# A change to a kernel

A Trainium2 kernel in raw Bass. Each change is traced through the code before it is run; then its result is given, and at the end why.

## The inputs

From the reference program:

~~~python
kernel_name = 'mk_xattn_ffn_d2_seqx_r4_0c3b82'
~~~

The reference program's inputs, by name, type and shape:

~~~text
x: float32 [1, 2048, 256]
ctx_1024: float32 [1, 1601, 256]
mask_BxS2_bf1: bool [1, 1601]
L0_xattn_Wq: float32 [256, 256]
L0_xattn_bq: float32 [256]
L0_xattn_Wk: float32 [256, 256]
L0_xattn_bk: float32 [256]
L0_xattn_Wv: float32 [256, 256]
L0_xattn_bv: float32 [256]
L0_xattn_Wo: float32 [256, 256]
L0_xattn_bo: float32 [256]
L0_ffn_router_w: float32 [256, 8]
L0_ffn_router_b: float32 [8]
L0_ffn_w1: float32 [8, 256, 2048]
L0_ffn_w2: float32 [8, 1024, 256]
L1_xattn_Wq: float32 [256, 256]
L1_xattn_bq: float32 [256]
L1_xattn_Wk: float32 [256, 256]
L1_xattn_bk: float32 [256]
L1_xattn_Wv: float32 [256, 256]
L1_xattn_bv: float32 [256]
L1_xattn_Wo: float32 [256, 256]
L1_xattn_bo: float32 [256]
L1_ffn_W1: float32 [8, 256, 1024]
L1_ffn_b1: float32 [8, 1024]
L1_ffn_W2: float32 [8, 1024, 256]
L1_ffn_b2: float32 [8, 256]
L1_ffn_gate_W: float32 [256, 8]
L1_ffn_shared_W: float32 [256, 256]
L1_ffn_shared_b: float32 [256]
L1_ffn_gamma: float32 [256]
L1_ffn_beta: float32 [256]
~~~

## The kernel

This version passes the check below. Parts that the changes do not touch are left out, as marked.

~~~python
import concourse.bass as bass
from concourse import mybir
from contextlib import ExitStack
fp32 = mybir.dt.float32
bf16 = mybir.dt.bfloat16
i32 = mybir.dt.int32
u32 = mybir.dt.uint32
u8 = mybir.dt.uint8
ALU = mybir.AluOpType
ACT = mybir.ActivationFunctionType
AX = mybir.AxisListType
LN_EXP = "natural_log_exp_and_others"
P = 128
S = 2048
SK = 1601
D = 256
DC = D // P
H = 16
HD = D // H
E = 8
HID = 1024
MC = HID // P
EPS = 1e-5
FILL = -1e8
QC = 512
NCH = S // QC
TC = QC // P
NT = S // P
G = 4
# ... lines 30 to 36 stand in the diff
NB = len(QPART)
ROW_MASK = NB * HD
ROW_MAX = ROW_MASK + 3
ROWS_ALL = ROW_MAX + 3
# ... lines 41 to 49 stand in the diff
    return na, nt + nt % 2
STATS = TC + 6
class Buffers:
    pass
def build(nc, io, stop=99):
    b = Buffers()
    ctx = ExitStack()
    with ctx:
        def sb(name, shape, dt=fp32):
            return ctx.enter_context(nc.sbuf_tensor(name, shape, dt))
        layer_sems = []
        def sem(name):
            layer_sems.append(nc.alloc_semaphore(name=name))
            return layer_sems[-1]
        b.sem = sem
# ... lines 65 to 69 left out
        b.kconst = sb("kconst", [P, 2])
# ... lines 71 to 84 left out
        arena = sb("arena", [P, 36000])
        b.used = 0
        def carve(shape, dt=fp32, at=None):
            n = 1
            for s in shape[1:]:
                n *= s
            words = n if dt in (fp32, i32, u32) else (n + 1) // 2 if dt == bf16 else (n + 3) // 4
            start = b.used if at is None else at
            b.used = start + words
            assert b.used <= 36000, b.used
            v = arena[:shape[0], start:start + words]
            if dt != fp32:
                v = v.bitcast(dt)
            v = v[:, 0:n]
            if len(shape) == 3:
                v = v.rearrange("p (a b) -> p a b", a=shape[1])
            if len(shape) == 4:
                v = v.rearrange("p (a b c) -> p a b c", a=shape[1], b=shape[2])
# ... lines 103 to 108 stand in the diff
        b.slot = sb("slot", [P, 2 * NT], u32)
        b.gate = sb("gate", [P, 2, NT])
        b.texp = sb("texp", [P, 40], u32)
        b.qd = [nc.dram_tensor(f"q_parts{l}", (3, D, S), bf16, kind="Internal").ap() for l in range(2)]
        b.kd = [nc.dram_tensor(f"k_parts{l}", (3, D, SK), bf16, kind="Internal").ap() for l in range(2)]
        b.xs = [nc.dram_tensor(f"sorted_in{l}", (routing(l + 1)[1] * P, D), fp32, kind="Internal").ap()
                for l in range(2)]
        b.ys = [nc.dram_tensor(f"sorted_out{l}", (routing(l + 1)[1] * P, D), fp32, kind="Internal").ap()
                for l in range(2)]
        phases = [lambda: setup(nc, b, io)]
        for l in range(2):
# ... lines 120 to 132 left out
def dump(nc, b, io):
    s = b.sem("dump")
# ... lines 135 to 139 left out
def setup(nc, b, io):
    zeros = b.carve([P, 1024], at=0)
    loaded, cleared, zero, made = (b.sem(n) for n in ("su_loaded", "su_cleared", "su_zero", "su_made"))
    with nc.Block() as block:
        @block.sync
        def _(sp):
            loads = [(b.x[:, :, :], io["x"].rearrange("(t p) d -> p t d", p=P)),
                     (b.kconst[:, :], io["kconst"]), (b.tri[:, :], io["tri"])]
# ... lines 148 to 154 left out
            for dst, src in loads:
                sp.dma_start(dst, src).then_inc(loaded, 16)
            sp.wait_ge(zero, 1)
            n = 0
            for l in range(2):
                rows = b.xs[l].shape[0] // P
                flat = b.xs[l].rearrange("(p a) d -> p (a d)", p=P)
                for at in range(0, rows * D, 1024):
                    sp.dma_start(flat[:, at:at + 1024], zeros[:, :]).then_inc(cleared, 16)
                    n += 1
            sp.wait_ge(loaded, 16 * len(loads))
# ... lines 166 to 174 left out
                                   pattern=[[-1, P]], channel_multiplier=1).then_inc(made, 1)
            pool.wait_ge(made, 5)
        @block.vector
        def _(dve):
            dve.memset(zeros[:, :], 0.0).then_inc(zero, 1)
def keys_values(nc, b, io, l):
    b.used = 0
    b.ks = b.carve([P, H, SKP], bf16)
    b.v = b.carve([P, KT, H * 32])
    b.attn_at = b.used
    ctxT = b.carve([P, DC, SK])
# ... lines 186 to 192 stand in the diff
        "loaded", "prod", "evac", "chain", "ready", "stored", "placed", "vprod", "vevac", "vzero"))
    with nc.Block() as block:
        @block.sync
        def _(sp):
            sp.dma_start(ctxT, io["ctxT"].rearrange("(c p) n -> p c n", p=P)).then_inc(loaded, 16)
            sp.dma_start(mask8, io["mask"].to_broadcast([P, SK])).then_inc(loaded, 16)
            for m in range(DC):
                sp.wait_ge(ready, m + 1)
                sp.dma_start(b.kd[l][:, m * P:(m + 1) * P, :].rearrange("r p n -> p r n"),
                             parts[:, :, 0:SK]).then_inc(stored, 16)
                sp.wait_ge(stored, 16 * (m + 1))
            for r in range(NB):
                sp.dma_start(b.ks[r * HD:(r + 1) * HD, :, 0:SK],
                             b.kd[l][KPART[r]].rearrange("(h d) n -> d h n", d=HD)).then_inc(placed, 16)
            sp.wait_ge(placed, 16 * NB)
        @block.tensor
        def _(pe):
            pe.wait_ge(loaded, 32)
            u = 0
            for m in range(DC):
                for at, width in KCOLS:
                    if u >= 4:
                        pe.wait_ge(evac, u - 3)
                    for kk in range(DC):
                        mm = pe.matmul(b.bank[u % 4][:, 0:width], b.wk[:, l, kk, m * P:(m + 1) * P],
                                       ctxT[:, kk, at:at + width], start=(kk == 0), stop=(kk == DC - 1))
                    mm.then_inc(prod, 1)
                    u += 1
            for k in range(KT):
                if k >= 4:
                    pe.wait_ge(vevac, k - 3)
                for kk in range(DC):
                    mm = pe.matmul(b.bank[4 + k % 4][0:KROWS[k], 0:D], ctxT[:, kk, k * P:k * P + KROWS[k]],
                                   b.wv[:, l, kk, :], start=(kk == 0), stop=(kk == DC - 1))
                mm.then_inc(vprod, 1)
# ... lines 228 to 237 stand in the diff
            def link(ins):
                count[0] += 1
# ... lines 240 to 250 stand in the diff
            u = 0
            for m in range(DC):
                for at, width in KCOLS:
                    dve.wait_ge(prod, u + 1)
                    if l == 0:
                        ins = dve.tensor_scalar(kf[:, at:at + width], b.bank[u % 4][:, 0:width],
                                                b.bk[:, l, m:m + 1], None, ALU.add)
                    else:
                        ins = dve.scalar_tensor_tensor(out=kf[:, at:at + width], in0=b.bank[u % 4][:, 0:width],
                                                       scalar=b.bk[:, l, m:m + 1], in1=mask[:, at:at + width],
                                                       op0=ALU.add, op1=ALU.mult)
                    ins.then_inc(evac, 1)
                    u += 1
                dve.wait_ge(evac, u)
                if m >= 1:
                    dve.wait_ge(stored, 16 * m)
                src = kf
                for r in range(3):
                    ins = dve.tensor_copy(parts[:, r, 0:SK], src[:, :])
                    if r == 2:
                        ins.then_inc(ready, 1)
                    else:
# ... lines 273 to 278 stand in the diff
                dve.tensor_tensor(b.v[0:n, k, :].rearrange("p (h c) -> p h c", c=32)[:, :, 0:HD],
                                  b.bank[4 + k % 4][0:n, 0:D].rearrange("p (h c) -> p h c", c=HD),
                                  b.bv[0:n, l, :].rearrange("p (h c) -> p h c", c=HD),
                                  ALU.add).then_inc(vevac, 1)
            dve.wait_ge(vevac, KT)
def norm_vector(dve, b, c, s, xn, src=None):
    src = b.x if src is None else src
    for j in range(TC):
        dve.bn_stats(b.stats[:, j, :], src[:, bass.ds(c * TC + j, 1), :].rearrange("p a d -> p (a d)")
                     ).then_inc(s.stat, 1)
    dve.wait_ge(s.stat, c * STATS + TC)
    even, odd = b.stats[:, :, 0:3], b.stats[:, :, 3:6]
    dve.tensor_tensor(b.mv[:, :, 0], even[:, :, 1], odd[:, :, 1], ALU.add).then_inc(s.stat, 1)
    dve.tensor_tensor(b.mv[:, :, 1], even[:, :, 1], odd[:, :, 1], ALU.subtract).then_inc(s.stat, 1)
    dve.tensor_tensor(b.var[:, :], even[:, :, 2], odd[:, :, 2], ALU.add).then_inc(s.stat, 1)
# ... lines 294 to 297 left out
    dve.tensor_scalar(b.var[:, :], b.var[:, :], 1.0 / D, EPS, ALU.mult, ALU.add).then_inc(s.stat, 1)
    dve.wait_ge(s.stat, c * STATS + STATS)
    dve.tensor_tensor(b.var[:, :], b.var[:, :], b.mv[:, :, 1], ALU.add).then_inc(s.vare, 1)
# ... lines 301 to 305 left out
    dve.tensor_scalar(b.newt[:, :], b.newt[:, :], -0.5, 1.5, ALU.mult, ALU.add).then_inc(s.newton, 1)
# ... lines 307 to 312 left out
def norm_scalar(act, b, c, s):
    act.wait_ge(s.vare, c + 1)
    act.activation(b.rstd[:, :], b.var[:, :], ACT.Ln).then_inc(s.root, 1)
    act.wait_ge(s.root, 2 * c + 1)
    act.activation(b.rstd[:, :], b.rstd[:, :], ACT.Exp, scale=-0.5).then_inc(s.root, 1)
def norm_sems(b, n):
    s = Buffers()
    s.stat, s.vare, s.root, s.newton, s.normed = (b.sem(n + x) for x in (
        "stat", "vare", "root", "newton", "normed"))
    return s
def queries(nc, b, io, l):
# ... lines 324 to 330 left out
    turned, copied, prod, evac, chain, ready, stored = (b.sem(n + x) for x in (
        "turned", "copied", "prod", "evac", "chain", "ready", "stored"))
    with nc.Block() as block:
# ... lines 334 to 350 left out
        def _(pe):
            with pe.Fori(0, NCH) as c:
                pe.wait_ge(s.normed, TC * c + TC)
                for kk in range(DC):
                    for j in range(TC):
                        mm = pe.transpose(b.bank[kk][:, j * P:(j + 1) * P], xn[:, j, kk * P:(kk + 1) * P],
                                          b.ident[:, :])
                    mm.then_inc(turned, 1)
                pe.wait_ge(copied, DC * c + DC)
                for m in range(DC):
                    for kk in range(DC):
                        mm = pe.matmul(b.bank[2 + m][:, :], b.wq[:, l, kk, m * P:(m + 1) * P],
                                       b.xnT[:, kk, :], start=(kk == 0), stop=(kk == DC - 1))
                    mm.then_inc(prod, 1)
                pe.wait_ge(evac, DC * c + DC)
        @block.vector
        def _(dve):
            with dve.Fori(0, NCH) as c:
                norm_vector(dve, b, c, s, lambda j: xn[:, j, :])
                k = 0
                for m in range(DC):
                    dve.wait_ge(prod, DC * c + m + 1)
                    dve.tensor_scalar(qf[:, m, :], b.bank[2 + m][:, :], b.bq[:, l, m:m + 1], HD ** -0.5,
                                      ALU.add, ALU.mult).then_inc(evac, 1)
# ... lines 375 to 387 left out
                            dve.wait_ge(chain, 8 * c + k)
                            src = rest[:, :]
                    dve.wait_ge(ready, 2 * c + m + 1)
                assert k == 8
                dve.wait_ge(turned, DC * c + DC)
                dve.wait_ge(stored, 48 * c + 48)
def load_queries(sp, b, l, q, c, loaded):
    for r in range(NB):
        sp.dma_start(q[r * HD:(r + 1) * HD, :, :],
                     b.qd[l][QPART[r], :, bass.ds(c * QC, QC)].rearrange("(h d) q -> d h q", d=HD)
                     ).then_inc(loaded, 16)
# ... lines 399 to 412 stand in the diff
    f.acc_out, f.turned, f.recip, f.scaled, f.turned2, f.copied2, f.proj, f.added, f.resid = (
        b.sem(n + x) for x in ("acc_out", "turned", "recip", "scaled", "turned2", "copied2", "proj",
                               "added", "resid"))
    return f
def finish_tensor(pe, b, l, c, f, accs, att, attT):
    for t in range(TC):
        if t == 0:
            pe.wait_ge(f.acc_out, G * c + G)
        for g in range(G):
            mm = pe.transpose(b.bank[t][:, g * P:(g + 1) * P], accs[:, g, t * P:(t + 1) * P], b.ident[:, :])
        mm.then_inc(f.turned, 1)
    for t in range(TC):
# ... lines 425 to 428 left out
        for kk in range(DC):
            mm = pe.transpose(o[:, kk * P:(kk + 1) * P], att[:, t % 2, kk * P:(kk + 1) * P], b.ident[:, :])
        mm.then_inc(f.turned2, 1)
        pe.wait_ge(f.copied2, TC * c + t + 1)
        for kk in range(DC):
            mm = pe.matmul(o[:, D:2 * D], attT[:, t % 2, kk, :], b.wo[:, l, kk, :],
                           start=(kk == 0), stop=(kk == DC - 1))
        mm.then_inc(f.proj, 1)
def finish_vector(dve, b, l, c, f, rsum, att, attT, out):
    for t in range(TC):
        dve.wait_ge(f.turned, TC * c + t + 1)
        rows = b.bank[t][:, :].rearrange("p (h c) -> p h c", c=32)
        dve.reciprocal(rsum[:, t, :], rows[:, :, HD]).then_inc(f.recip, 1)
# ... lines 442 to 444 left out
        dve.tensor_tensor(att[:, t % 2, :].rearrange("p (h c) -> p h c", c=HD), rows[:, :, 0:HD],
                          rsum[:, t, :].rearrange("p (h a) -> p h a", a=1).to_broadcast([P, H, HD]),
# ... lines 447 to 450 left out
def end_vector(dve, c, f, valued):
    dve.wait_ge(f.resid, TC * c + TC)
    dve.wait_ge(valued, (c + 1) * G * KT)
def finish_tile(dve, b, l, c, f, t, att, attT, out):
# ... lines 455 to 462 left out
    dve.tensor_tensor(out[:, :], o[:, D:2 * D], b.bo[:, l, :], ALU.add).then_inc(f.added, 1)
    dve.wait_ge(f.added, TC * c + t + 1)
    row = b.x[:, bass.ds(c * TC + t, 1), :].rearrange("p a d -> p (a d)")
    dve.tensor_tensor(row, row, out[:, :], ALU.add).then_inc(f.resid, 1)
def attention0(nc, b, io):
    b.used = b.attn_at
    q = b.carve([P, H, QC], bf16)
    ring = b.carve([P, NW, QC])
    accs = b.carve([P, G, QC])
    rsum = b.carve([P, TC, H])
    att = b.carve([P, 2, D])
# ... lines 474 to 481 stand in the diff
        @block.sync
# ... lines 483 to 489 stand in the diff
        def _(pe):
            with pe.Fori(0, NCH) as c:
# ... lines 492 to 530 stand in the diff
        @block.scalar
        def _(act):
            act.preload_act_table_set(LN_EXP)
            with act.Fori(0, NCH) as c:
# ... lines 535 to 554 stand in the diff
def attention1(nc, b, io):
    b.used = b.attn_at
    q = b.carve([P, H, QC], bf16)
    ring = b.carve([P, NW, QC])
    accs = b.carve([P, G, QC])
    rsum = b.carve([P, TC, H])
    att = b.carve([P, 2, D])
    attT = b.carve([P, 2, DC, P])
    out = b.carve([P, D])
    mx2 = b.carve([P, HG * TC, 2])
    mx = b.carve([P, HG * TC])
    mparts = b.carve([P, P], bf16)
    mrows = b.carve([3 * HG * TC, P], bf16)
    n = "a1_"
    loaded, ones, zeroed, scored, exped, valued, mscored, mread, mchain, mcut, mturned, mcopied, placed = (
        b.sem(n + x) for x in ("loaded", "ones", "zeroed", "scored", "exped", "valued", "mscored", "mread", "mchain",
                               "mcut", "mturned", "mcopied", "placed"))
    f = finish_sems(b, n)
    NPV = G * KT
    MU = HG * TC
    MH = 2 * MU
    bT = b.bank[3][:, 0:P // 2].bitcast(bf16)
    with nc.Block() as block:
        @block.gpsimd
        def _(pool):
            pool.memset(mparts[:, :], 0.0).then_inc(zeroed, 1)
            pool.wait_ge(zeroed, 1)
            pool.memset(q[ROW_MASK:P, :, :], 1.0).then_inc(ones, 1)
        @block.sync
        def _(sp):
            def place_maxima(before):
                for g in range(G):
                    sp.wait_ge(mcopied, before * G + g + 1)
                    for r in range(3):
                        sp.dma_start(q[ROW_MAX + r:ROW_MAX + r + 1, g * HG:(g + 1) * HG, :]
# ... lines 590 to 592 left out
            load_queries(sp, b, 1, q, 0, loaded)
            with sp.Fori(1, NCH) as c:
                place_maxima(c - 1)
                sp.wait_ge(scored, c * UC)
                load_queries(sp, b, 1, q, c, loaded)
            place_maxima(NCH - 1)
            sp.wait_ge(placed, 48 * G * NCH)
            sp.wait_ge(loaded, 16 * NB * NCH)
        @block.tensor
        def _(pe):
            pe.wait_ge(ones, 1)
            with pe.Fori(0, NCH) as c:
                pe.wait_ge(loaded, 16 * NB * (c + 1))
                def max_half(g, m):
                    j, t = divmod(m // 2, TC)
                    h = g * HG + j
                    if m >= 2:
                        pe.wait_ge(mread, (c * G + g) * MH + m - 1)
                    elif m == 0 and g >= 1:
                        pe.wait_ge(mread, (c * G + g) * MH)
                        pe.wait_ge(mcopied, c * G + g)
                    lo = 3 + 2 * (m % 2)
                    for n, (at, width) in enumerate(KCOLS[2 * (m % 2):2 * (m % 2) + 2]):
                        mm = pe.matmul(b.bank[lo + n][:, 0:width], q[0:ROW_MAX, h, t * P:(t + 1) * P],
                                       b.ks[0:ROW_MAX, h, at:at + width], start=True, stop=True)
                    mm.then_inc(mscored, 1)
                def max_rows(g):
# ... lines 620 to 639 stand in the diff
                for g in range(G):
                    made = 0
                    for r in range(U):
                        i = g * U + r
                        scores(i)
                        if r % HG == 0 and i >= HG:
                            values(i // HG - 1)
                        if g < G - 1:
                            while made < MH * (r + 1) // (U - 4) and made < MH:
                                max_half(g + 1, made)
                                made += 1
                    if g < G - 1:
                        max_rows(g + 1)
                values(NPV - 1)
# ... lines 654 to 657 left out
        def _(dve):
            dve.wait_ge(zeroed, 1)
            with dve.Fori(0, NCH) as c:
                for g in range(G):
                    for m in range(MH):
# ... lines 663 to 666 left out
                        else:
                            src = b.banks56[:, 0:SK - 1024]
# ... lines 669 to 688 left out
                    if g >= 1:
                        dve.wait_ge(placed, 48 * (c * G + g))
                    dve.tensor_copy(mrows[:, :], bT[0:3 * MU, :]).then_inc(mcopied, 1)
                finish_vector(dve, b, 1, c, f, rsum, att, attT, out)
                end_vector(dve, c, f, valued)
                dve.wait_ge(placed, 48 * G * (c + 1))
        @block.scalar
        def _(act):
            act.preload_act_table_set(LN_EXP)
            with act.Fori(0, NCH) as c:
                def sums_out(g):
# ... lines 700 to 710 stand in the diff
                sums_out(G - 1)
                act.wait_ge(f.turned, TC * c + TC)
                act.wait_ge(valued, (c + 1) * NPV)
def tile_of(x, c, j):
    return x[:, bass.ds(c * TC + j, 1), :].rearrange("p a d -> p (a d)")
def route(nc, b, io, l):
    top = l + 1
    NA, T = routing(top)
    b.used = 0
    b.shared = b.carve([P, NT, D])
    b.expert_at = b.used
# ... lines 722 to 748 left out
    loaded, turned, copied, kept, prod, evac, chain, onehots, counted, shifted, exped, placed, sent, act_done = (
        b.sem(n + x) for x in ("loaded", "turned", "copied", "kept", "prod", "evac", "chain", "onehots",
                               "counted", "shifted", "exped", "placed", "sent", "act_done"))
    NL = 7 if l else 5
    with nc.Block() as block:
        @block.sync
        def _(sp):
            sp.dma_start(gate_w, io[f"gate{l}"].rearrange("(c p) e -> p c e", p=P)).then_inc(loaded, 16)
            sp.dma_start(iota_e, io["iota"][0:1, 0:E].to_broadcast([P, E])).then_inc(loaded, 16)
            sp.dma_start(iota_rows, io["iota"][1:2, 0:NA].to_broadcast([P, NA])).then_inc(loaded, 16)
            sp.dma_start(iota_t, io["iota"][0:1, 0:T].to_broadcast([P, T])).then_inc(loaded, 16)
            if l == 0:
                src = io["gate_bias"].rearrange("(a n) -> a n", a=1)
                for j in range(TC):
                    sp.dma_start(logit_bias[:, j * E:(j + 1) * E], src.to_broadcast([P, E])).then_inc(loaded, 16)
            else:
                sp.dma_start(shared_w, io["shared_w"].rearrange("(c p) n -> p c n", p=P)).then_inc(loaded, 16)
                sp.dma_start(shared_b, io["shared_b"].rearrange("(a n) -> a n", a=1).to_broadcast([P, D])
                             ).then_inc(loaded, 16)
            sp.wait_ge(loaded, 16 * (4 + (TC if l == 0 else 2)))
        NLOAD = 16 * (4 + (TC if l == 0 else 2))
        @block.scalar
        def _(act):
# ... lines 772 to 778 left out
            if l == 0:
                act.activation(expd[:, :, :], expd[:, :, :], ACT.Exp).then_inc(exped, 1)
            else:
                act.activation(expd[:, :, 0], expd[:, :, 0], ACT.Exp).then_inc(exped, 1)
# ... lines 783 to 785 left out
        def _(pe):
            pe.wait_ge(loaded, NLOAD)
            with pe.Fori(0, NCH) as c:
                pe.wait_ge(s.normed, TC * c + TC)
                for kk in range(DC):
                    for j in range(TC):
                        mm = pe.transpose(b.bank[kk][:, j * P:(j + 1) * P], xn[:, j, kk * P:(kk + 1) * P],
                                          b.ident[:, :])
                    mm.then_inc(turned, 1)
                pe.wait_ge(copied, DC * c + DC)
                for j in range(TC):
                    for kk in range(DC):
                        mm = pe.matmul(b.bank[2][:, j * E:(j + 1) * E], b.xnT[:, kk, j * P:(j + 1) * P],
                                       gate_w[:, kk, :], start=(kk == 0), stop=(kk == DC - 1))
                mm.then_inc(prod, 1)
                if l == 1:
                    for j in range(TC):
                        for kk in range(DC):
                            mm = pe.matmul(b.bank[3 + j][:, 0:D], b.xnT[:, kk, j * P:(j + 1) * P],
                                           shared_w[:, kk, :], start=(kk == 0), stop=(kk == DC - 1))
                        mm.then_inc(prod, 1)
# ... lines 807 to 823 left out
        def _(dve):
            dve.wait_ge(loaded, NLOAD)
            flat = logits.rearrange("p t e -> p (t e)")
            with dve.Fori(0, NCH) as c:
# ... lines 828 to 831 left out
                if l == 0:
                    dve.tensor_tensor(out, b.bank[2][:, 0:TC * E], logit_bias[:, :], ALU.add).then_inc(evac, 1)
                else:
                    dve.tensor_copy(out, b.bank[2][:, 0:TC * E]).then_inc(evac, 1)
                    for j in range(TC):
                        dve.wait_ge(prod, per * c + 2 + j)
                        dve.tensor_tensor(tile_of(b.shared, c, j), b.bank[3 + j][:, 0:D], shared_b[:, :],
                                          ALU.add).then_inc(evac, 1)
# ... lines 840 to 843 left out
            def link(ins):
                count[0] += 1
                ins.then_inc(chain, 1)
                dve.wait_ge(chain, count[0])
# ... lines 848 to 861 left out
            link(dve.tensor_copy(at_f[:, :, :], best_at[:, :, 0:top].rearrange("p t r -> p r t")))
# ... lines 863 to 866 left out
            dve.wait_ge(exped, 1)
            if l == 0:
                link(dve.tensor_reduce(b.gate[:, 1, :], expd[:, :, :], AX.X, ALU.add))
                link(dve.reciprocal(b.gate[:, 0, :], b.gate[:, 1, :]))
            else:
                link(dve.tensor_scalar(b.gate[:, 1, :], expd[:, :, 0], 1.0, None, ALU.add))
                link(dve.reciprocal(b.gate[:, 0, :], b.gate[:, 1, :]))
                link(dve.tensor_tensor(b.gate[:, 1, :], expd[:, :, 0], b.gate[:, 0, :], ALU.mult))
            dve.wait_ge(counted, 1)
            link(dve.tensor_copy(totals.rearrange("p a e -> p (a e)"), b.bank[1][:, 0:NA * E]))
            for e in range(E):
                dve.tensor_tensor_scan(upto[:, e, :], b.ones[:, 0:NA], totals[:, :, e], 0.0,
                                       ALU.mult, ALU.add).then_inc(chain, 1)
            count[0] += E
            dve.wait_ge(chain, count[0])
            link(dve.tensor_tensor(fills[:, :, :], upto[:, :, NA - 1:NA].to_broadcast([P, E, NA]),
                                   iota_rows.rearrange("p (a n) -> p a n", a=1).to_broadcast([P, E, NA]),
                                   ALU.is_gt))
            link(dve.tensor_reduce(tiles[:, :], fills[:, :, :], AX.X, ALU.add))
            link(dve.tensor_tensor_scan(ends[:, :], b.ones[:, 0:E], tiles[:, :], 0.0, ALU.mult, ALU.add))
            link(dve.tensor_tensor(base[:, :], ends[:, :], tiles[:, :], ALU.subtract))
            link(dve.tensor_scalar(base[:, :], base[:, :], float(P), None, ALU.mult))
            link(dve.tensor_tensor(place.rearrange("p a e -> p (a e)"), b.bank[0][:, 0:NA * E],
                                   totals.rearrange("p a e -> p (a e)"), ALU.subtract))
            link(dve.tensor_tensor(place[:, :, :], place[:, :, :], upto.rearrange("p e a -> p a e"), ALU.add))
            link(dve.tensor_tensor(place[:, :, :], place[:, :, :],
                                   base.rearrange("p (a e) -> p a e", a=1).to_broadcast([P, NA, E]), ALU.add))
            link(dve.tensor_tensor(place[:, :, :], place[:, :, :], onehot[:, :, :], ALU.mult))
            link(dve.tensor_reduce(place_f[:, :], place[:, :, :], AX.X, ALU.add))
            dve.tensor_copy(b.slot[:, 0:NA], place_f[:, :]).then_inc(placed, 1)
            link(dve.tensor_tensor(owner[:, :, :],
# ... lines 898 to 900 left out
            link(dve.tensor_reduce(owner_f[:, :], owner[:, :, :], AX.X, ALU.add))
            link(dve.tensor_scalar(b.texp[:, 0:T], owner_f[:, :], float(E - 1), None, ALU.min))
# ... lines 903 to 905 left out
def experts(nc, b, io, l):
    _, T = routing(l + 1)
# ... lines 908 to 910 left out
    w2 = [b.carve([P, MC, D]) for _ in range(2)]
    b1 = [b.carve([P, MC]) for _ in range(2)]
    b2 = [b.carve([1, D]) for _ in range(2)]
    xt = [b.carve([P, D]) for _ in range(2)]
    xT = [b.carve([P, DC, P]) for _ in range(2)]
    gated = [b.carve([P, HID]) for _ in range(2)]
    h = [b.carve([P, MC, P]) for _ in range(2)]
    y = [b.carve([P, D]) for _ in range(2)]
    now = b.carve([1, 2], u32)
    n = f"e{l}_"
    named, turned, turned_out, up, active, hidden, down, y_out = (
# ... lines 922 to 928 stand in the diff
        @block.gpsimd
        def _(pool):
            def name(t, k):
                pool.tensor_copy(now[0:1, k:k + 1], b.texp[0:1, bass.ds(t, 1)]).then_inc(named, 1)
            for k in range(2):
# ... lines 934 to 952 stand in the diff
            def store(t, k):
# ... lines 954 to 964 stand in the diff
                sp.wait_ge(stored[k], 16 * (T // 2))
        @block.tensor
        def _(pe):
            def turn(t, k, p):
                pe.wait_ge(rows_in[k], 16 * (p + 1))
                if not (isinstance(t, int) and t < 1):
                    pe.wait_ge(turned_out, t)
                for kk in range(DC):
                    mm = pe.transpose(TURN[:, kk * P:(kk + 1) * P], xt[k][:, kk * P:(kk + 1) * P], b.ident[:, :])
                mm.then_inc(turned, 1)
            def up_half(t, k, half):
                for part in range(2 - l):
                    bank = b.bank[half + 2 * part] if l == 0 else b.bank[2 * k + half]
                    for m in range(MC // 2):
                        for kk in range(DC):
                            at = part * HID + (half * MC // 2 + m) * P
                            mm = pe.matmul(bank[:, m * P:(m + 1) * P], w1[k][:, kk, at:at + P], xT[k][:, kk, :],
                                           start=(kk == 0), stop=(kk == DC - 1))
# ... lines 983 to 989 stand in the diff
                    if not (isinstance(t, int) and t < before):
                        pe.wait_ge(hidden, NH * (t - before + 1))
                    up_half(t, k, half)
            def fall(t, k, p):
                pe.wait_ge(down_in[k], 16 * ND * (p + 1))
                pe.wait_ge(hidden, NH * (t + 1))
                if not (isinstance(t, int) and t < 2):
                    pe.wait_ge(y_out, t - 1)
                out = b.bank[4 + k]
                for m in range(MC):
                    mm = pe.matmul(out[:, 0:D], h[k][:, m, :], w2[k][:, m, :], start=(m == 0),
                                   stop=(l == 0 and m == MC - 1))
                if l == 1:
                    mm = pe.matmul(out[:, 0:D], b.ones[0:1, :], b2[k], start=False, stop=True)
                mm.then_inc(down, 1)
            def pair(p):
                rise(2 * p + 1, 1, p)
                fall(2 * p, 0, p)
                rise(2 * p + 2, 0, p + 1)
                fall(2 * p + 1, 1, p)
            rise(0, 0, 0)
            pair(0)
            with pe.Fori(1, T // 2 - 1) as p:
                pair(p)
# ... lines 1014 to 1017 left out
        def _(act):
            def tile(p, k):
                t = 2 * p + k
                first = isinstance(p, int) and p == 0
                for half in range(NH):
                    act.wait_ge(up, NH * t + half + 1)
                    if l == 0:
                        if not first:
                            act.wait_ge(hidden, NH * (t - 1))
                        act.activation(gated[k][:, half * 512:(half + 1) * 512], b.bank[half][:, :],
                                       ACT.Silu).then_inc(active, 1)
# ... lines 1029 to 1035 stand in the diff
                                                 ACT.Gelu, bias=b1[k][:, at:at + 1])
                        ins.then_inc(hidden, 1)
            for k in range(2):
                tile(0, k)
            with act.Fori(1, T // 2) as p:
                for k in range(2):
                    tile(p, k)
        @block.vector
        def _(dve):
            def turn_out(t, k):
                dve.wait_ge(turned, t + 1)
                dve.tensor_copy(xT[k].rearrange("p a q -> p (a q)"), TURN[:, 0:D]).then_inc(turned_out, 1)
            def gate(t, k):
                for half in range(NH):
                    dve.wait_ge(active, NH * t + half + 1)
# ... lines 1051 to 1074 left out
def combine(nc, b, io, l):
    top = l + 1
    NA, _ = routing(top)
# ... lines 1078 to 1085 left out
    gathered, halved, mixes, loaded, scaled, summed, final, written = (b.sem(n + x) for x in (
        "gathered", "halved", "mixes", "loaded", "scaled", "summed", "final", "written"))
    with nc.Block() as block:
# ... lines 1089 to 1094 left out
        if l == 0:
            @block.vector
            def _(dve):
                dve.wait_ge(gathered, 16 * NA)
                for t in range(NT):
                    dve.scalar_tensor_tensor(out=b.x[:, t, :], in0=got[:, t, :], scalar=b.gate[:, 0, t:t + 1],
                                             in1=b.x[:, t, :], op0=ALU.mult, op1=ALU.add).then_inc(mixes, 1)
# ... lines 1102 to 1104 left out
        def _(sp):
            sp.dma_start(gamma, io["gamma"].rearrange("(a n) -> a n", a=1).to_broadcast([P, D])).then_inc(loaded, 16)
            sp.dma_start(beta, io["beta"].rearrange("(a n) -> a n", a=1).to_broadcast([P, D])).then_inc(loaded, 16)
# ... lines 1108 to 1116 left out
        def _(dve):
# ... lines 1118 to 1120 left out
            for t in range(NT):
                dve.scalar_tensor_tensor(out=mixed[:, t, :], in0=got[:, t, :], scalar=b.gate[:, 0, t:t + 1],
                                         in1=b.shared[:, t, :], op0=ALU.mult, op1=ALU.add).then_inc(mixes, 1)
            for t in range(NT):
                dve.wait_ge(mixes, NT + t)
                dve.scalar_tensor_tensor(out=mixed[:, t, :], in0=got[:, NT + t, :],
                                         scalar=b.gate[:, 1, t:t + 1], in1=mixed[:, t, :], op0=ALU.mult,
                                         op1=ALU.add).then_inc(mixes, 1)
            dve.wait_ge(mixes, 2 * NT)
            dve.wait_ge(loaded, 32)
            with dve.Fori(0, NCH) as c:
# ... lines 1132 to 1135 left out
                for j in range(TC):
                    dve.wait_ge(scaled, TC * c + j + 1)
                    dve.tensor_tensor(xn[:, j, :], xn[:, j, :], beta[:, :], ALU.add).then_inc(summed, 1)
                for j in range(TC):
                    dve.wait_ge(summed, TC * c + j + 1)
                    dve.tensor_tensor(tile_of(b.x, c, j), tile_of(b.x, c, j), xn[:, j, :],
                                      ALU.add).then_inc(final, 1)
def kernel(**inputs):
# ... lines 1144 to 1148 left out
    arrays = {"x": a["x"][0], "ctxT": a["ctx_1024"][0].T, "mask": a["mask_BxS2_bf1"].view(_np.uint8)}
# ... lines 1150 to 1163 left out
    kconst = _np.zeros((P, 2), _np.float32)
    rest = _np.float32(FILL)
    for r in range(3):
        part = (_np.array([rest]).view(_np.uint32) & _np.uint32(0xFFFF0000)).view(_np.float32)[0]
        rest = rest - part
        kconst[ROW_MASK + r] = (-part, part)
        kconst[ROW_MAX + r] = (0.0, -1.0)
    arrays["kconst"] = kconst
# ... lines 1172 to 1179 left out
~~~

## The check

Each version is built for the chip and then run in the instruction-level simulator with its race detector on. The run must end, and the outputs must be finite and agree with the reference within bounds. A version can fail by a data race, a semaphore race, a deadlock, NaN or inf, wrong values, a read of memory that it has not written, or a refusal by the build. The simulator fills memory that was never written with NaN and refuses most reads of bytes that still belong to an earlier tile.

## Change 1, to the kernel above

~~~diff
--- before.py
+++ after.py
@@ -30,7 +30,7 @@
 HG = H // G
 KT = (SK + P - 1) // P
 KROWS = [min(P, SK - P * k) for k in range(KT)]
-SKP = SK + 1
+SKP = KT * P
 KCOLS = [(n, min(512, SK - n)) for n in range(0, SK, 512)]
 QPART = [0, 0, 0, 1, 1, 2]
 KPART = [0, 1, 2, 0, 1, 0]
@@ -41,9 +41,10 @@
 U = HG * KT
 UC = G * U
 NW = 12
-NS0 = 6
+NS0 = 3
 NS1 = 3
-LAG = 3
+PC2 = UC // 2
+CLIP = 6
 def routing(top):
     na = NT * top
     nt = na + E - 1
@@ -103,6 +104,7 @@
             return v
         b.carve = carve
         psum = ctx.enter_context(nc.psum_tensor("psum", [P, 8 * 512], fp32))
+        b.psum = psum
         b.bank = [psum[:, 512 * i:512 * (i + 1)] for i in range(8)]
         b.banks34 = psum[:, 3 * 512:5 * 512]
         b.banks56 = psum[:, 5 * 512:7 * 512]
@@ -186,7 +188,7 @@
     kf = b.carve([P, SK])
     rest = b.carve([P, SK])
     parts = b.carve([P, 3, SKP], bf16)
-    mask = b.carve([P, SK])
+    mask = b.carve([P, SKP])
     mask8 = b.carve([P, SK], u8)
     n = f"kv{l}_"
     loaded, prod, evac, chain, ready, stored, placed, vprod, vevac, vzero = (b.sem(n + x) for x in (
@@ -228,10 +230,17 @@
         @block.gpsimd
         def _(pool):
             v4 = b.v.rearrange("p k (h c) -> p (k h) c", c=32)
-            pool.memset(v4[:, :, 16:32], 0.0).then_inc(vzero, 1)
+            full = (KT - 1) * H
+            pool.memset(v4[:, 0:full, 16:32], 0.0).then_inc(vzero, 1)
             pool.wait_ge(vzero, 1)
-            pool.memset(v4[:, :, 16:17], 1.0).then_inc(vzero, 1)
+            pool.memset(v4[:, full:KT * H, :], 0.0).then_inc(vzero, 1)
             pool.wait_ge(vzero, 2)
+            pool.memset(v4[:, 0:full, 16:17], 1.0).then_inc(vzero, 1)
+            pool.wait_ge(vzero, 3)
+            pool.memset(v4[0:KROWS[-1], full:KT * H, 16:17], 1.0).then_inc(vzero, 1)
+            pool.wait_ge(vzero, 4)
+            pool.memset(b.ks[0:ROW_MASK, :, SK:SKP], 0.0).then_inc(vzero, 1)
+            pool.wait_ge(vzero, 5)
         @block.vector
         def _(dve):
             count = [0]
@@ -240,11 +249,12 @@
                 ins.then_inc(chain, 1)
                 dve.wait_ge(chain, count[0])
             dve.wait_ge(loaded, 32)
-            link(dve.tensor_copy(mask[:, :], mask8[:, :]))
+            link(dve.memset(mask[:, SK:SKP], 0.0))
+            link(dve.tensor_copy(mask[:, 0:SK], mask8[:, :]))
             if l == 1:
                 rows = slice(ROW_MASK, P)
                 for h in range(H):
-                    dve.tensor_scalar(b.ks[rows, h, 0:SK], mask[rows, :], b.kconst[rows, 0:1],
+                    dve.tensor_scalar(b.ks[rows, h, :], mask[rows, :], b.kconst[rows, 0:1],
                                       b.kconst[rows, 1:2], ALU.mult, ALU.add).then_inc(chain, 1)
                 count[0] += H
                 dve.wait_ge(chain, count[0])
@@ -273,6 +283,7 @@
                         link(ins)
                         link(dve.tensor_tensor(rest[:, :], src[:, :], parts[:, r, 0:SK], ALU.subtract))
                         src = rest
+            dve.wait_ge(vzero, 2)
             for k in range(KT):
                 dve.wait_ge(vprod, k + 1)
                 n = KROWS[k]
@@ -399,14 +410,13 @@
 def key_tile(i):
     g, r = divmod(i, U)
     k, j = divmod(r, HG)
-    return g, k, j, KROWS[k]
-def value_product(pe, b, ring, t, c, g, k, acc, done):
-    n = KROWS[k]
+    return g, k, j
+def value_product(pe, b, ring, g, k, acc, done):
     for j in range(HG):
         h = g * HG + j
         i = (g * KT + k) * HG + j
-        mm = pe.matmul(acc[32 * j:32 * j + 32, :], b.v[0:n, k, 32 * h:32 * h + 32],
-                       ring[0:n, i % NW, :], start=(k == 0), stop=(k == KT - 1))
+        mm = pe.matmul(acc[32 * j:32 * j + 32, :], b.v[:, k, 32 * h:32 * h + 32],
+                       ring[:, i % NW, :], start=(k == 0), stop=(k == KT - 1))
     mm.then_inc(done, 1)
 def finish_sems(b, n):
     f = Buffers()
@@ -474,8 +484,8 @@
     attT = b.carve([P, 2, DC, P])
     out = b.carve([P, D])
     n = "a0_"
-    loaded, scored, clipped, logged, exped, weighted, valued = (b.sem(n + x) for x in (
-        "loaded", "scored", "clipped", "logged", "exped", "weighted", "valued"))
+    loaded, scored, clipped, clipped_act, logged, exped, weighted, valued = (b.sem(n + x) for x in (
+        "loaded", "scored", "clipped", "clipped_act", "logged", "exped", "weighted", "valued"))
     f = finish_sems(b, n)
     NPV = G * KT
     with nc.Block() as block:
@@ -483,7 +493,7 @@
         def _(sp):
             load_queries(sp, b, 0, q, 0, loaded)
             with sp.Fori(1, NCH) as c:
-                sp.wait_ge(scored, c * UC)
+                sp.wait_ge(scored, c * PC2)
                 load_queries(sp, b, 0, q, c, loaded)
             sp.wait_ge(loaded, 16 * NB * NCH)
         @block.tensor
@@ -492,39 +502,44 @@
                 pe.wait_ge(loaded, 16 * NB * (c + 1))
                 def values(v):
                     g, k = divmod(v, KT)
-                    pe.wait_ge(weighted, c * UC + HG * (v + 1))
+                    pe.wait_ge(weighted, c * PC2 + 2 * (v + 1))
                     if k == 0 and g >= 2:
                         pe.wait_ge(f.acc_out, G * c + g - 1)
-                    value_product(pe, b, ring, "", c, g, k, b.bank[6 + g % 2], valued)
-                for i in range(UC):
-                    g, k, j, rows = key_tile(i)
-                    if i % HG == 1 and i > 2 * HG:
-                        values(i // HG - 3 + 1)
+                    value_product(pe, b, ring, g, k, b.bank[6 + g % 2], valued)
+                for i in range(PC2):
                     if i >= NS0:
-                        pe.wait_ge(weighted, c * UC + i - NS0 + 1)
-                    pe.matmul(b.bank[i % NS0][0:rows, :], b.ks[0:ROW_MASK, g * HG + j, k * P:k * P + rows],
-                              q[0:ROW_MASK, g * HG + j, :], start=True, stop=True).then_inc(scored, 1)
+                        pe.wait_ge(weighted, c * PC2 + i - NS0 + 1)
+                    for u in (2 * i, 2 * i + 1):
+                        g, k, j = key_tile(u)
+                        mm = pe.matmul(b.bank[u % (2 * NS0)][:, :],
+                                       b.ks[0:ROW_MASK, g * HG + j, k * P:(k + 1) * P],
+                                       q[0:ROW_MASK, g * HG + j, :], start=True, stop=True)
+                    mm.then_inc(scored, 1)
+                    if i % 2 == 0 and i >= 4:
+                        values(i // 2 - 2)
                 for v in range(NPV - 2, NPV):
                     values(v)
                 finish_tensor(pe, b, 0, c, f, accs, att, attT)
                 pe.wait_ge(f.resid, TC * c + TC)
+        def pair(x, i, n):
+            return x[:, 1024 * (i % n):1024 * (i % n) + 1024]
+        rings = ring.rearrange("p a q -> p (a q)")
+        by_act = [i % CLIP == CLIP - 1 for i in range(PC2)]
         @block.vector
         def _(dve):
             with dve.Fori(0, NCH) as c:
-                for i in range(UC + LAG):
-                    if i < UC:
-                        _, _, _, rows = key_tile(i)
-                        dve.wait_ge(scored, c * UC + i + 1)
-                        if i >= NW:
-                            dve.wait_ge(valued, c * NPV + (i - NW) // HG + 1)
-                        dve.tensor_scalar(ring[0:rows, i % NW, :], b.bank[i % NS0][0:rows, :], 0.0, None,
+                for i in range(PC2 + 1):
+                    if i < PC2 and not by_act[i]:
+                        dve.wait_ge(scored, c * PC2 + i + 1)
+                        if i >= NW // 2:
+                            dve.wait_ge(valued, c * NPV + (i - NW // 2) // 2 + 1)
+                        dve.tensor_scalar(pair(rings, i, NW // 2), pair(b.psum, i, NS0), 0.0, None,
                                           ALU.min).then_inc(clipped, 1)
-                    if i >= LAG:
-                        o = i - LAG
-                        _, _, _, rows = key_tile(o)
-                        dve.wait_ge(exped, c * UC + o + 1)
-                        dve.scalar_tensor_tensor(out=ring[0:rows, o % NW, :], in0=b.bank[o % NS0][0:rows, :],
-                                                 scalar=1.0, in1=ring[0:rows, o % NW, :], op0=ALU.add,
+                    if i >= 1:
+                        o = i - 1
+                        dve.wait_ge(exped, c * PC2 + o + 1)
+                        dve.scalar_tensor_tensor(out=pair(rings, o, NW // 2), in0=pair(b.psum, o, NS0),
+                                                 scalar=1.0, in1=pair(rings, o, NW // 2), op0=ALU.add,
                                                  op1=ALU.max).then_inc(weighted, 1)
                 finish_vector(dve, b, 0, c, f, rsum, att, attT, out)
                 end_vector(dve, c, f, valued)
@@ -535,20 +550,22 @@
                 def sums_out(g):
                     act.wait_ge(valued, c * NPV + (g + 1) * KT)
                     act.activation(accs[:, g, :], b.bank[6 + g % 2][:, :], ACT.Copy).then_inc(f.acc_out, 1)
-                for i in range(UC + 1):
-                    if i < UC:
-                        _, _, _, rows = key_tile(i)
-                        act.wait_ge(clipped, c * UC + i + 1)
-                        act.activation(ring[0:rows, i % NW, :], ring[0:rows, i % NW, :], ACT.Ln,
-                                       bias=1.0, scale=-1.0).then_inc(logged, 1)
-                    if i >= 1:
-                        o = i - 1
-                        _, _, _, rows = key_tile(o)
-                        act.wait_ge(logged, c * UC + o + 1)
-                        act.activation(ring[0:rows, o % NW, :], ring[0:rows, o % NW, :], ACT.Exp,
-                                       scale=-1.0).then_inc(exped, 1)
-                    if i > U and i % U == 4 * HG:
-                        sums_out(i // U - 1)
+                for i in range(PC2):
+                    tile = pair(rings, i, NW // 2)
+                    if by_act[i]:
+                        act.wait_ge(scored, c * PC2 + i + 1)
+                        if i >= NW // 2:
+                            act.wait_ge(valued, c * NPV + (i - NW // 2) // 2 + 1)
+                        act.activation(tile, pair(b.psum, i, NS0), ACT.Relu, scale=-1.0).then_inc(clipped_act, 1)
+                        act.wait_ge(clipped_act, c * sum(by_act) + sum(by_act[:i + 1]))
+                    else:
+                        act.wait_ge(clipped, c * (PC2 - sum(by_act)) + i + 1 - sum(by_act[:i]))
+                    act.activation(tile, tile, ACT.Ln, bias=1.0,
+                                   scale=1.0 if by_act[i] else -1.0).then_inc(logged, 1)
+                    act.wait_ge(logged, c * PC2 + i + 1)
+                    act.activation(tile, tile, ACT.Exp, scale=-1.0).then_inc(exped, 1)
+                    if i > U // 2 and i % (U // 2) == 2 * HG:
+                        sums_out(i // (U // 2) - 1)
                 sums_out(G - 1)
                 act.wait_ge(f.turned, TC * c + TC)
                 act.wait_ge(valued, (c + 1) * NPV)
@@ -620,20 +637,20 @@
                     pe.wait_ge(mcut, c * G + g + 1)
                     pe.transpose(bT, mparts, b.identb[:, :]).then_inc(mturned, 1)
                 def scores(i):
-                    g, k, j, rows = key_tile(i)
+                    g, k, j = key_tile(i)
                     h = g * HG + j
                     if i % U == 0:
                         pe.wait_ge(placed, 48 * (c * G + g + 1))
                     if i >= NS1:
                         pe.wait_ge(exped, c * UC + i - NS1 + 1)
-                    pe.matmul(b.bank[i % NS1][0:rows, :], b.ks[0:ROWS_ALL, h, k * P:k * P + rows],
+                    pe.matmul(b.bank[i % NS1][:, :], b.ks[0:ROWS_ALL, h, k * P:(k + 1) * P],
                               q[0:ROWS_ALL, h, :], start=True, stop=True).then_inc(scored, 1)
                 def values(v):
                     g, k = divmod(v, KT)
                     pe.wait_ge(exped, c * UC + HG * (v + 1))
                     if k == 0 and g >= 1:
                         pe.wait_ge(f.acc_out, G * c + g)
-                    value_product(pe, b, ring, "", c, g, k, b.bank[7], valued)
+                    value_product(pe, b, ring, g, k, b.bank[7], valued)
                 for m in range(MH):
                     max_half(0, m)
                 max_rows(0)
@@ -700,11 +717,10 @@
                     act.wait_ge(valued, c * NPV + (g + 1) * KT)
                     act.activation(accs[:, g, :], b.bank[7][:, :], ACT.Copy).then_inc(f.acc_out, 1)
                 for i in range(UC):
-                    _, _, _, rows = key_tile(i)
                     act.wait_ge(scored, c * UC + i + 1)
                     if i >= NW:
                         act.wait_ge(valued, c * NPV + (i - NW) // HG + 1)
-                    act.activation(ring[0:rows, i % NW, :], b.bank[i % NS1][0:rows, :], ACT.Exp
+                    act.activation(ring[:, i % NW, :], b.bank[i % NS1][:, :], ACT.Exp
                                    ).then_inc(exped, 1)
                     if i > U and i % U == 3:
                         sums_out(i // U - 1)
@@ -922,7 +938,7 @@
         b.sem(n + x) for x in ("named", "turned", "turned_out", "up", "active", "hidden", "down", "y_out"))
     rows_in, up_in, down_in, stored = (
         [b.sem(f"{n}{x}{k}") for k in range(2)] for x in ("rows_in", "up_in", "down_in", "stored"))
-    ND = 1 + l
+    ND = 1 + 2 * l
     NH = 2
     TURN = b.bank[7]
     with nc.Block() as block:
@@ -934,19 +950,21 @@
                 name(k, k)
             with pool.Fori(0, T // 2 - 1) as p:
                 for k in range(2):
-                    pool.wait_ge(down_in[k], 16 * ND * (p + 1))
+                    pool.wait_ge(up_in[k], 16 * (p + 1))
                     name(2 * p + k + 2, k)
         @block.sync
         def _(sp):
-            def load(t, k):
+            def load_up(t, k):
                 sp.wait_ge(named, t + 1)
                 sp.dma_start(xt[k], b.xs[l][bass.ds(t * P, P), :]).then_inc(rows_in[k], 16)
                 e = sp.value_load(now[0:1, k:k + 1], min_val=0, max_val=E - 1)
                 sp.dma_start(w1[k], io[f"w1_{l}"][bass.ds(e, 1)].rearrange("a (c p) n -> p (a c) n", p=P)
                              ).then_inc(up_in[k], 16)
+                return e
+            def load_down(e, k):
                 if l == 1:
                     sp.dma_start(b1[k], io["b1"][bass.ds(e, 1)].rearrange("a p c -> p (a c)")
-                                 ).then_inc(up_in[k], 16)
+                                 ).then_inc(down_in[k], 16)
                     sp.dma_start(b2[k], io["b2"][bass.ds(e, 1), :]).then_inc(down_in[k], 16)
                 sp.dma_start(w2[k], io[f"w2_{l}"][bass.ds(e, 1)].rearrange("a (c p) n -> p (a c) n", p=P)
                              ).then_inc(down_in[k], 16)
@@ -954,11 +972,14 @@
                 sp.wait_ge(y_out, t + 1)
                 sp.dma_start(b.ys[l][bass.ds(t * P, P), :], y[k]).then_inc(stored[k], 16)
             for k in range(2):
-                load(k, k)
+                load_down(load_up(k, k), k)
             with sp.Fori(0, T // 2 - 1) as p:
                 for k in range(2):
-                    store(2 * p + k, k)
-                    load(2 * p + k + 2, k)
+                    t = 2 * p + k
+                    sp.wait_ge(up, NH * (t + 1))
+                    e = load_up(t + 2, k)
+                    store(t, k)
+                    load_down(e, k)
             for k in range(2):
                 store(T - 2 + k, k)
             for k in range(2):
@@ -983,7 +1004,7 @@
                 mm.then_inc(up, 1)
             def rise(t, k, p):
                 turn(t, k, p)
-                pe.wait_ge(up_in[k], 16 * ND * (p + 1))
+                pe.wait_ge(up_in[k], 16 * (p + 1))
                 pe.wait_ge(turned_out, t + 1)
                 for half in range(NH):
                     before = 1 if l == 0 else 2
@@ -1029,7 +1050,7 @@
                     else:
                         if not first:
                             act.wait_ge(down, t - 1)
-                        act.wait_ge(up_in[k], 16 * ND * (p + 1))
+                        act.wait_ge(down_in[k], 16 * ND * (p + 1))
                         for m in range(MC // 2):
                             at = half * MC // 2 + m
                             ins = act.activation(h[k][:, at, :], b.bank[2 * k + half][:, m * P:(m + 1) * P],
~~~

### Trace

1. The hunks, in order.
- `SKP = KT * P`: 1602 becomes 1664, which resizes `b.ks` and `parts`.
- `NS0` becomes 3, `LAG` goes, `PC2 = 104` and `CLIP = 6` are added.
- `b.psum` is exposed.
- `mask` grows to `[P, SKP]`.
- Pool runs five memsets on `b.v` and the pad of `b.ks`; `vzero` runs to 5.
- DVE zeroes the mask pad and writes `b.ks[96:128]` over all columns.
- `dve.wait_ge(vzero, 2)` precedes the value evacuation.
- `key_tile` and `value_product` use all 128 rows.
- `attention0` gains `clipped_act` and works in pairs: banks 0-5, ring slots 0-11.
- `attention1` scores, Exp and values use all 128 rows.
- `experts`: `ND = 1 + 2 * l`, `b1` moves to `down_in`, `load` is split, pool waits on `up_in`.

2. Constants: KT = 13, `KROWS[-1]` = 65, HG = 4, U = 52, UC = 208, NPV = 52, ROW_MASK = 96, ROWS_ALL = 102.

3. Does the arena hold? `ks` takes 13312 words and `v` 6656, so `attn_at` = 19968. `keys_values` adds 3202 + 1601 + 1601 + 2496 + 1664 + 401, giving 30933. `attention1` adds 4096 + 6144 + 2048 + 64 + 512 + 512 + 256 + 32 + 16 + 64 + 64, giving 33776. Both are below 36000.

4. Who writes the pad bytes that are now read? `b.ks[0:96, :, 1601:1664]` comes from the last pool memset. Rows 96-127 come from the `tensor_scalar` over `mask[rows, :]`, whose pad is written by the linked memset. Layer 0 reads only rows 0-95. `b.v` tile 12 is zeroed whole, then column 16 is set on rows 0-64. The bf16 start at element 1601 is a multiple of 2 bytes, which the Trainium skill, "SBUF — State Buffer", gives as the alignment rule. Every new read has a writer.

5. Do these writes collide? The whole-tile memset overlaps the DVE write to `b.v[0:65, 12, :, 0:16]`, and `dve.wait_ge(vzero, 2)` orders the two. Later pool memsets touch column 16 only, against DVE columns 0-15. The pad memset covers columns 1601 and up, the placing DMAs `0:SK`. Each pool memset waits for the one before it, so `vzero` = 2 has a single meaning.

6. Do pad keys change values? In layer 0 the pad score is 0, the weight max(1, 1) = 1, and it multiplies zero rows of `b.v`, the ones column included. In layer 1 mask 0 yields `part`, so the score is about -1e8 minus the maximum and Exp gives 0. `max_half` still uses `KCOLS`. The pad adds nothing.

7. Slots in `attention0`. Pair i writes banks (2i)%6 and (2i+1)%6, which is `pair(b.psum, i, 3)`: i = 4 gives banks 2, 3 and columns 1024-2047. Ring pair i%6 holds slots 2i%12 and (2i+1)%12, and `value_product` reads slot u%12. `values(v)` needs pairs 2v and 2v+1 and waits for `weighted` = 2(v+1). PE issues v = 0 at i = 4, v = 49 at i = 102, then 50 and 51: all 52. Two-bank reads are legal by the Trainium skill, "Advanced Engine Details and Errata".

8. Counts. `by_act` holds at i = 5, 11, ..., 101: 17 pairs, leaving 87 for `clipped`. At i = 6 ACT waits for 7 - 1 = 6, and DVE has clipped 0-4 and 6. At i = 103 it waits for 104 - 17 = 87. `clipped_act` reaches 17 per chunk. `scored`, `logged`, `exped` and `weighted` each reach 104, matching SP's `c * PC2`.

9. Arithmetic. Relu(-s) = -min(s, 0), so Ln with scale 1.0 gives ln(1 - min(s, 0)), as on the DVE path. The Trainium skill, "ScalarE: Activation LUTs", puts relu in every table set, so `LN_EXP` serves it.

10. Is a bank touched by two engines at once? PE rewrites pair i after `weighted` = i - 2, that is after the DVE read of pair i - 3; the clip or Relu of that pair precedes it through `exped`. While ACT reads pair 5 (banks 4, 5), DVE can read pair 4 (banks 2, 3) or pair 6 (banks 0, 1). Its read of pair 5 waits for `exped` = 6. `finish_tensor` follows `values(51)`, which waits for `weighted` = 104. The banks stay apart.

11. Ring reuse. Pair i overwrites pair i - 6, read by `values((i - 6) // 2)`, and both writers wait for that count plus 1. The Relu at i = 5 has no such wait. In chunk 0 the slot is fresh; in later chunks `act.wait_ge(valued, (c + 1) * NPV)` at the end of the previous trip covers it. `end_vector` does the same for DVE. Relu, Ln and Exp on one tile are chained by `clipped_act` and `logged`.

12. Deadlock in `attention0`? PE at i needs `weighted` = i - 2, which DVE issues in its trip i - 2 after `scored` = i - 1, already issued. DVE at i = 10 needs `valued` = 3, issued at PE i = 8. `sums_out` runs at i = 34, 60, 86 and needs values 12, 25, 38, issued at PE i = 28, 54, 80. PE needs `acc_out` = 1 at i = 56 and 2 at i = 82, given at ACT i = 34 and 60. No cycle forms.

13. `experts` counts. T is 24 and 40. `up_in[k]` gets one DMA per tile, waited as 16(p+1). `down_in[k]` gets 1 or 3, which equals ND. `up` rises once per half, so `NH * (t + 1)` marks the end of `rise(t)`.

14. Is the earlier prefetch safe? `xt[k]` and `w1[k]` for t + 2 load after `sp.wait_ge(up, NH * (t + 1))`. The transposes of t finished before `turned_out` = t + 1, which `rise` waits for. PE's waits on `rows_in[k]` and `up_in[k]` precede `up`, and pool's wait on `up_in[k]` precedes `named`, so the next 16 increments cannot meet an older wait. `now[k]` is overwritten after the `w1` DMA, whose address needed the `value_load`; `load_down` uses `e`, not `now`.

15. `b1`, `b2` and `w2` load after `store` waits for `y_out` = t + 1. That follows `fall(t)`, which follows `hidden` and so ACT's read of `b1` and its wait on `down_in`. The DVE lines that increment `y_out` are left out.

16. Deadlock in `experts`? At p = 0, k = 0, SP needs `up` = 2 from `rise(0)`, then `named` = 3, then `y_out` = 1, which needs `rise(1)` and `fall(0)`, both loaded in the prologue. At k = 1, `y_out` = 2 needs `rise(2)`, loaded just before, and `fall(1)`. The last trip loads T - 2 and T - 1. ACT gets `b1` at the same point as before, after the store.

17. No step found a fault. The riskiest new access is the early DMA into `xt[k]` and `w1[k]`, closed by `sp.wait_ge(up, NH * (t + 1))`. Next comes the whole-tile memset of `b.v`, closed by `dve.wait_ge(vzero, 2)`. The remaining risk lies in lines left out. The forecast is a pass.

Verdict before the run: it passes the check (chance of passing: 76 in 100).

### Result

The version failed with a data race.

~~~text
RaceCondition: Single-core race (core 0)
WRITE(arena) without proper synchronization with prior op WRITE(arena) which is Pool instruction #15, but this WRITE is only synchronized with Pool instructions through #10. The current op is SDMA packets on HWDGE queue of SP (qSPDynamicHW) engines 0,1,2,3,4,5,6,7,8,9,10,11,12,13,14,15 (#39 on engine 0).
The two writes touch different bytes of one aligned 4-byte SBUF block, which the hardware read-modify-writes as a unit.
Prior Instruction I-206 :  PL Memset wait:S[kv0_vzero]>=4 out=[dt.bfloat16@arena_set+1601:[[72000, 96], [1664, 16], [1, 63]]] mode=Const constant=0  update:S[kv0_vzero]++1
Current Instruction I-131 :  SP DMACopy wait:S[kv0_stored]>=32 out=[dt.bfloat16@arena_set:[[72000, 16], [1664, 16], [1, 1601]]] in=[dt.bfloat16@k_parts0_set:[[1601, 16], [25616, 16], [1, 1601]]] queue=qSPDynamicHW mode=Copy oob_is_err=True cce_op=AluOpType.bypass single_packet=False ant_dge_precooked=True  update:S[kv0_placed]+=16
~~~

## Trying a fix

The prior write is I-206, Pool #15: the fifth memset, on `b.ks[0:ROW_MASK, :, SK:SKP]`, bf16 from element 1601, 63 long, increment `kv0_vzero`. The current one is I-131, the first placing DMA: 16 partitions, elements 0 to 1600, increment `kv0_placed`. Elements 1600 and 1601 share bytes 3200 to 3203, one aligned word of each head row. I-131 waits only for `kv0_stored` >= 32, which brings Pool order through #10. The new pad memset set this off; disjoint columns were not enough. A repair by order must cover all six placing DMAs and the memset. Waiting for `vzero` = 5 before their loop serves both layers and keeps the odd start. No other printed pad shares a word: `mask` and `b.v` are fp32, and DVE writes whole `b.ks` rows on other partitions.

~~~diff
--- before.py
+++ after.py
@@ -204,4 +204,5 @@
                              parts[:, :, 0:SK]).then_inc(stored, 16)
                 sp.wait_ge(stored, 16 * (m + 1))
+            sp.wait_ge(vzero, 5)
             for r in range(NB):
                 sp.dma_start(b.ks[r * HD:(r + 1) * HD, :, 0:SK],
~~~

The fifth increment belongs to the pad memset, so every placing DMA now follows it and keeps the zero beside element 1600. Pool waits only for its own `vzero`, so no cycle can form, and no sixth increment exists. Space and other counts stay unchanged. The first fault stopped the run in layer 0's `keys_values`; the paired attention and the earlier expert loads are therefore untested, and some of their lines are left out. That is the main risk. Chance of passing: 85 in 100.

The patched version passed the check.

The run confirms that the wait closes the race in both layers and that no second fault follows; the patched version was not run on a chip. It cures the fault and gives up the overlap of the placing DMAs with the memsets. The cause's "which brings Pool order through #10" is false: no line behind `stored` waits for Pool's memsets, #11 to #15, so order through #10 predates them.

## Why change 1 failed

In the kernel before the change the placing DMA needed no such order, because nothing in `keys_values` wrote column 1601.

Harm on a chip is unsettled. The Trainium skill, "SBUF — State Buffer", reports DMAs writing exactly the intended bytes, bf16 at 2 bytes past a 4-byte boundary included. A read-modify-write with no other write in between would also leave exactly those bytes, so this result neither refutes nor confirms the message's account of two unordered writers.

The trace in hindsight. Step 5 visited the pair and closed it wrongly: "The pad memset covers columns 1601 and up, the placing DMAs `0:SK`." It assumed that disjoint columns need no order, and never looked for a wait between pool and SP. Step 4 had noted "The bf16 start at element 1601 is a multiple of 2 bytes", but that settles only whether the operand is legal, not whether two writers may share a block.

The printed code gave the odd `SK = 1601`, the bf16 layout and the missing wait; the 4-byte rule came with the message. Step 17 then ranked the expert prefetch and the `b.v` memset as riskiest and left this pair out. Both of those orderings held when the patched version ran to the end. The counts in steps 2, 3, 7, 8, 12 and 13 recount correctly.

To carry over. When a new engine write fills the pad beside a region that a DMA writes in a 1- or 2-byte SBUF tensor, turn the boundary into bytes. If it is not a multiple of 4, the checker treats an engine write and a DMA write that meet there as a race unless something orders them, such as the semaphore wait here.
